# A change to a kernel

A Trainium2 kernel in raw Bass. Each change is traced through the code before it is run; then its result is given, and at the end why.

## The inputs

From the reference program:

~~~python
kernel_name = 'mk_early_fusion_d1_tok_img256_r4_9b449a'
~~~

The reference program's inputs, by name, type and shape:

~~~text
x: float32 [128, 64, 64, 1]
txt: float32 [128, 32, 64]
L0_tok_p_w: float32 [3, 32]
L0_tok_p_b: float32 [32]
L0_tok_fw1: float32 [4, 32, 32, 12, 12, 2]
L0_tok_fw2: float32 [4, 32, 32, 12, 12, 2]
L0_tok_w_w: float32 [4, 32, 32]
L0_tok_w_b: float32 [4, 32]
L0_tok_bn_g: float32 [4, 32]
L0_tok_bn_b: float32 [4, 32]
L0_tok_q_w: float32 [32, 1]
L0_tok_q_b: float32 [1]
L0_attn_E: float32 [64, 256]
L0_attn_Dx: float32 [256, 64]
L0_attn_Dy: float32 [256, 64]
L0_ffn_Wr: float32 [64, 8]
L0_ffn_W1s: float32 [64, 256]
L0_ffn_b1s: float32 [256]
L0_ffn_W2s: float32 [256, 64]
L0_ffn_b2s: float32 [64]
L0_ffn_W1p: float32 [8, 64, 256]
L0_ffn_b1p: float32 [8, 256]
L0_ffn_W2p: float32 [8, 256, 64]
L0_ffn_b2p: float32 [8, 64]
~~~

## The kernel

This version passes the check below. Parts that the changes do not touch are left out, as marked.

~~~python
from contextlib import ExitStack
import numpy as np
import concourse.bass as bass
from concourse import mybir
F32 = mybir.dt.float32
ALU = mybir.AluOpType
ACT = mybir.ActivationFunctionType
AX = mybir.AxisListType
P = 128
S = 64
C = 32
G = P // C
PX = S * S
M1 = M2 = 12
KX = 2 * M1
MODES = M1 * M2
HALF = MODES // 2
CH = 512
NCH = PX // CH
NB = 18
EPS = 1e-5
DECAY = 0.97
Y2, YZ, PAIR, DCZ = 0, 2 * NB + 1, 4 * NB + 2, 4 * NB + 13
ACC = DCZ + 2
def shape_constants():
# ... lines 26 to 30 left out
    row = np.zeros((S, 32))
# ... lines 32 to 47 left out
    for g in range(G):
        for s in range(2):
            for a2 in range(2):
                for r in range(4):
                    for b in range(4):
                        p, x = 32 * g + 16 * a2 + 4 * r + b, 16 * r + 4 * (2 * s + a2) + b
                        c, sn = np.cos(ang * x * kx), np.sin(ang * x * kx)
                        for k in range(2):
                            cols, part = slice(16 * k, 16 * k + M1), slice(M1 * k, M1 * k + M1)
# ... lines 57 to 81 left out
    centred = lin.astype(f) - lin.astype(f).mean()
# ... lines 83 to 103 left out
def at_least(eng, sem, value):
    if isinstance(value, int) and value <= 0:
        return
    eng.wait_ge(sem, value)
def walk(eng, n, body, head=2):
# ... lines 109 to 123 left out
class Semaphores:
    def __init__(self, ctx, nc):
        def sem(name):
            return ctx.enter_context(nc.semaphore(name))
        self.in_a = sem("in_a")
        self.in_b = sem("in_b")
        self.par_in = sem("par_in")
        self.const_in = sem("const_in")
        self.u_in0 = sem("u_in0")
# ... lines 133 to 135 left out
        self.y_in0 = sem("y_in0")
        self.y_in1 = sem("y_in1")
        self.bn_done = sem("bn_done")
        self.tr_done = sem("tr_done")
        self.vt_ready = sem("vt_ready")
        self.fy_done = sem("fy_done")
# ... lines 142 to 144 left out
        self.fx_done = sem("fx_done")
        self.sp_ready = sem("sp_ready")
        self.sp_out0 = sem("sp_out0")
        self.sp_out1 = sem("sp_out1")
        self.w_in = sem("w_in")
# ... lines 150 to 154 left out
        self.y_out0 = sem("y_out0")
        self.y_out1 = sem("y_out1")
        self.ix_done = sem("ix_done")
        self.s_ready = sem("s_ready")
# ... lines 159 to 167 left out
        self.step = sem("step")
        self.aggr = sem("aggr")
        self.pe_step = sem("pe_step")
        self.act_step = sem("act_step")
# ... lines 172 to 210 left out
        self.pj_in = sem("pj_in")
        self.lx_done = sem("lx_done")
        self.lx_ready = sem("lx_ready")
# ... lines 214 to 219 stand in the diff
    nc.gpsimd.sem_clear(sems.range)
    nc.all_engine_barrier()
class Chain:
    def __init__(self, eng, sem, base=0):
        self.eng, self.sem, self.base, self.n = eng, sem, base, 0
    def then(self, ins):
        self.n += 1
        ins.then_inc(self.sem, 1)
        self.eng.wait_ge(self.sem, self.base + self.n)
# ... lines 229 to 260 left out
    rows, turned = slice(64 * k, 64 * k + C), slice(64 * k + C, 64 * k + 2 * C)
# ... lines 262 to 279 left out
def image_phase(nc, sems, K, images, isp, fw, par, d):
    s = sems
    B = K["images"]
    with ExitStack() as ctx:
        def sb(name, shape):
            return ctx.enter_context(nc.sbuf_tensor("im_" + name, shape, F32))
        px, vt, at, sx = sb("u", [P, PX]), sb("vt", [P, G, 1024]), sb("at", [P, 2, C, 32]), sb("sx", [P, 6, B])
        raw, ct, signed = sb("raw", [P, C * MODES]), sb("ct", [P, 2, HALF]), sb("signed", [P, 2, C])
        lift, rows_x, mid, dc = sb("lift", [4, P]), sb("rows", [P, 4]), sb("mid", [P, 2]), sb("dc", [1, B])
        ps = ctx.enter_context(nc.psum_tensor("im_ps", [P, 2, 4, CH], F32))
        gram, wflat, view = K["gram"], K["mixw"][:, :, :].rearrange("p m r -> p (m r)"), spectra(K)
        block = ctx.enter_context(nc.Block())
# ... lines 292 to 336 left out
        def _(pool):
            pool.wait_ge(s.in_b, 16)
            nc.gpsimd.tensor_copy(view[:, :, 1], ct[:, 1].rearrange("p (x e o) -> p e x o", e=6, o=1).broadcast_to([P, 6, M1, B]))\
                .then_inc(s.xm_a, 1)
# ... lines 341 to 443 left out
    B = K["images"]
# ... lines 445 to 456 left out
        rows = slice(C * g, C * g + C)
# ... lines 458 to 461 left out
        rows = slice(C * g, C * g + C)
# ... lines 463 to 488 left out
    ve = nc.vector
    B = K["images"]
# ... lines 491 to 563 left out
def norm_vector(nc, dve, s, K, B, first, scale_bias, w, t, st, ones, ps, between=None):
    ve = nc.vector
# ... lines 566 to 575 left out
        c.then(ve.scalar_tensor_tensor(out=gram[:, 0:1], in0=gram[:, 3:4], scalar=-1.0 / PX, in1=gram[:, 0:1],
                                       op0=ALU.mult, op1=ALU.add))
# ... lines 578 to 603 left out
    c.then(ve.scalar_tensor_tensor(out=t[:, 13:14], in0=t[:, 3:4], scalar=1.0 / PX, in1=K["w_b"][:, 0:1],
                                   op0=ALU.mult, op1=ALU.add))
# ... lines 606 to 641 left out
        block = vt[:, k // 32, C * (k % 32):C * (k % 32) + C]
        ins = nc.tensor.matmul(ps[C * (k % 4):C * (k % 4) + C, :], block, block, start=(k < 4), stop=(k >= P - 4))
    return ins
def modes_window(K, i):
    B = K["images"]
# ... lines 647 to 650 left out
def layer_phase(nc, sems, tag, K, V, n, images, par, fw, layer, scale_bias):
# ... lines 652 to 654 left out
    with ExitStack() as ctx:
        v = ctx.enter_context(nc.sbuf_tensor(f"p_v{tag}", [P, 3, PX], F32))
        vt = ctx.enter_context(nc.sbuf_tensor(f"p_vt{tag}", [P, G, 1024], F32))
        at = ctx.enter_context(nc.sbuf_tensor(f"p_at{tag}", [P, 2, C, 32], F32))
        sp = ctx.enter_context(nc.sbuf_tensor(f"p_sp{tag}", [P, G, 6, 32], F32))
        st = ctx.enter_context(nc.sbuf_tensor(f"p_t{tag}", [P, 2, 16, C, 2], F32))
        yt = ctx.enter_context(nc.sbuf_tensor(f"p_yt{tag}", [P, 6, G, C], F32))
        ps = ctx.enter_context(nc.psum_tensor(f"p_ps{tag}", [P, 2, 4, CH], F32))
# ... lines 663 to 666 left out
        w_in = [s.mixw_in, s.w_tmp, s.mix_low, s.mix_high]
        u_in, u_out = [s.u_in0, s.u_in1], [s.u_out0, s.u_out1, s.u_out2, s.u_in2]
        loads, before = (2, 4) if first else (1, 0)
# ... lines 670 to 680 left out
        block = ctx.enter_context(nc.Block())
# ... lines 682 to 723 left out
        def _(pool):
            for i in range(n - 1):
                pool.wait_ge(s.sp_ready, i + 2)
                for j in range(2):
                    for k in range(2):
                        nc.gpsimd.tensor_copy(view[64 * k:64 * k + 64, :, j, :, G * i:G * i + G],
                                              sp[64 * j:64 * j + 64, :, :, 16 * k:16 * k + M1].rearrange("p g k x -> p k x g"))\
                            .then_inc(s.sx_done, 1)
                pool.wait_ge(s.sx_done, 4 * i + 4)
                if 1 <= i < 1 + PIECES:
                    pool.wait_ge(w_in[(i - 1) % 4], 16 * ((i - 1) // 4 + 1))
                    for piece in range(2 * (i - 1), 2 * (i - 1) + 2):
                        turn_weights(pool, s.w_fix, K, piece)
                    pool.wait_ge(s.w_fix, 4 * i)
# ... lines 738 to 897 left out
def last_phase(nc, sems, K, L, V, n, par, layer, scale_bias, d, h_img, project, spread):
    s = sems
    B = G * n
    NV = 9
    scale, bias = scale_bias
    with ExitStack() as ctx:
        def sb(name, shape):
            return ctx.enter_context(nc.sbuf_tensor("l_" + name, shape, F32))
# ... lines 906 to 908 left out
        ps = ctx.enter_context(nc.psum_tensor("l_ps", [P, 8, CH], F32))
# ... lines 910 to 915 left out
        sy, hb = xf[:, 4 * PX:4 * PX + 16 * B], v[5]
# ... lines 917 to 923 left out
        block = ctx.enter_context(nc.Block())
        @block.gpsimd
        def _(pool):
            nc.gpsimd.memset(L["ones"][:, :], 1.0).then_inc(s.yo_zero, 1)
        @block.sync
        def _(eng):
# ... lines 930 to 950 left out
            hv = h_img.rearrange("n g (r a m) -> (n g) a r m", r=4, a=4)
# ... lines 952 to 1029 left out
            nc.tensor.matmul(ps[:, 7, 1:2], L["ones"][:, :], qs[0:C, 1:2], start=True, stop=True).then_inc(s.wq_done, 1)
# ... lines 1031 to 1082 left out
def operator(nc, ctx, sems, d, h_img):
    B = d["x"].shape[0]
    n = B // G
    layers = d["w_w"].shape[0]
    def sb(name, shape, c=ctx):
        return c.enter_context(nc.sbuf_tensor("k_" + name, shape, F32))
# ... lines 1089 to 1105 left out
    par = {"w_w": d["w_w"], "w_b": d["w_b"], "bn_g": d["bn_g"], "bn_b": d["bn_b"]}
# ... lines 1107 to 1109 left out
    for name, shape in (("lift_px", [P, P]), ("lift_st", [P, 4])):
# ... lines 1111 to 1124 left out
def token_constants(T, D):
    t = np.arange(T)
    gap = t[None, :] - 1 - t[:, None]
    decay = np.where(gap >= 0, np.float64(DECAY) ** np.maximum(gap, 0), 0.0)
    return {"decay": decay.astype(np.float32)}
def norm_statistics(nc, chain, st, w, eps):
    ve = nc.vector
    me, se, mo, so = (st[:, :, j] for j in (1, 2, 4, 5))
    chain.then(ve.tensor_tensor(w[:, 0], me, mo, ALU.add))
    chain.then(ve.tensor_tensor(w[:, 1], me, mo, ALU.subtract))
    chain.then(ve.tensor_tensor(w[:, 2], se, so, ALU.add))
    chain.then(ve.tensor_scalar(w[:, 0], w[:, 0], 0.5, None, ALU.mult))
    chain.then(ve.scalar_tensor_tensor(out=w[:, 1], in0=w[:, 1], scalar=0.25, in1=w[:, 1], op0=ALU.mult, op1=ALU.mult))
    chain.then(ve.scalar_tensor_tensor(out=w[:, 2], in0=w[:, 2], scalar=1.0 / S, in1=eps, op0=ALU.mult, op1=ALU.add))
# ... lines 1139 to 1236 stand in the diff
    for half in range(2):
        rows = slice(D * half, D * half + D)
        eng.dma_start(X["w1"][rows, 0, :], d["W1s"]).then_inc(done, 16)
        eng.dma_start(X["w1"][rows, 1:, :], d["W1p"].rearrange("e d f -> d e f")).then_inc(done, 16)
        eng.dma_start(X["units"][rows, :], d["eye"][0:D, 0:D]).then_inc(done, 16)
    eng.dma_start(X["w2"][:, 0], d["W2s"].rearrange("(t p) d -> p t d", p=P)).then_inc(done, 16)
    for e in range(E):
        eng.dma_start(X["w2"][:, 1 + e], d["W2p"][e].rearrange("(t p) d -> p t d", p=P)).then_inc(done, 16)
    with nc.allow_non_contiguous_dma("biases to partitions"):
# ... lines 1246 to 1274 stand in the diff
                pe.wait_ge(s.vt_ready, i + 1)
                at_least(pe, s.u_in0, 2 * i)
# ... lines 1277 to 1285 stand in the diff
                pe.wait_ge(s.u_in0, 2 * i + 2)
                pe.wait_ge(s.u_in1, 2 * i + 2)
# ... lines 1288 to 1299 stand in the diff
                if i >= 1:
# ... lines 1301 to 1363 stand in the diff
            for sweep in range(5):
                c.then(ve.scalar_tensor_tensor(out=sm[:, 1:T], in0=sg[:, 0:T - 1], scalar=DECAY, in1=us[:, 1:T],
                                               op0=ALU.mult, op1=ALU.add))
                c.then(ve.tensor_scalar(sg[:, :], sm[:, :], 1e12, 1.0, ALU.mult, ALU.min))
# ... lines 1368 to 1377 stand in the diff
        body(k, k % 2, k // 2)
    if n > HEAD + 2:
        with eng.Fori(HEAD // 2, n // 2 - 1) as m:
            body(2 * m, 0, m)
# ... lines 1382 to 1388 stand in the diff
    n, HT, CT = B // NB, 4 * T, NB * T
    READ, VALUE, ROW = (slice(NB * j, NB * j + NB) for j in range(3))
    NORM = 10
    with ExitStack() as ctx:
        def sb(name, shape):
            return ctx.enter_context(nc.sbuf_tensor("at_" + name, shape, F32))
        cf = sb("cf", [P, 2, 2, CT])
        x = sb("x", [P, 2, 2, CT])
        hb = sb("h", [T, 2, NB, D])
        sc = sb("sc", [T, CT])
        lat = sb("lat", [P, 2, HT])
        y = sb("y", [P, 2, CT])
        vr = sb("vr", [T, NB, D])
        e2 = sb("e2", [T, NB, D])
        e2t = sb("e2t", [P, 2, HT])
        le = sb("le", [T, 2, NB, D])
# ... lines 1405 to 1410 stand in the diff
        ps_t = ctx.enter_context(nc.psum_tensor("at_pt", [P, CH], F32))
        ps_y = [ctx.enter_context(nc.psum_tensor(f"at_py{b}", [P, CH], F32)) for b in range(2)]
        ps_v = ctx.enter_context(nc.psum_tensor("at_pv", [T, CH], F32))
        logits = [t[0:T, HT:HT + 4 * 8] for t in (ps_t, ps_l)]
        cf_in, h_in, le_in, e_out = [s.u_in0, s.u_in1], [s.y_in0, s.y_in1], [s.sp_out0, s.sp_out1], [s.u_out0, s.u_out1]
        block = ctx.enter_context(nc.Block())
        def valid(step):
            return not isinstance(step, int) or 0 <= step < n
        def every_second(t, h):
# ... lines 1420 to 1427 stand in the diff
                    for q in range(2):
# ... lines 1429 to 1443 stand in the diff
            gp = nc.gpsimd
            def scale(j, par, r):
                pool.wait_ge(cf_in[par], 32 * r + 32)
# ... lines 1447 to 1460 stand in the diff
        @block.scalar
        def _(act):
            def normed(out, src, par, cols, sem):
# ... lines 1464 to 1467 left out
            def body(k, par, r):
                act.wait_ge(s.aggr, k + 1)
                nc.scalar.activation(w[:, par, 4], w[:, par, 3], ACT.Sqrt).then_inc(s.act_step, 1)
                if valid(k + 1):
                    act.wait_ge(s.t2_done, k + 2)
                    nc.scalar.copy(lat[:, 1 - par, :], ps_l[:, 0:HT]).then_inc(s.a2_ready, 1)
                j = k - 1
                if valid(j):
                    act.wait_ge(s.wq_ready, k + 1)
                    normed(vr, vr, par, VALUE, s.hq_done)
                j = k - 3
                if valid(j):
                    act.wait_ge(s.tt_done, j + 1)
                    at_least(act, e_out[1 - par], 32 * (r - 2 + par))
                    nc.scalar.copy(e2t[:, 1 - par, :], ps_t[:, 0:HT]).then_inc(s.t_ready, 1)
                if valid(k):
                    act.wait_ge(s.ix_done, k + 1)
                    at_least(act, s.hq_ready, k)
                    nc.scalar.copy(vr[:, :, :].rearrange("t b d -> t (b d)"), ps_v[:, :]).then_inc(s.yo_ready, 1)
                if valid(j):
                    act.wait_ge(s.t_ready, j + 1)
                    for h in range(2):
                        act.dma_start(e2t_dram[:, bass.ds(CT * j + HT * h, HT)], e2t[D * h:D * h + D, 1 - par, :]).then_inc(e_out[1 - par], 16)
                j = k - 2
                if valid(j):
                    act.wait_ge(s.wq_ready, k + 1)
                    normed(e2, hb[:, par], par, ROW, s.pw_done)
                j = k - 3
                if valid(j):
                    act.wait_ge(s.um_done, j + 1)
                    for h in range(2):
                        nc.scalar.copy(W["gate"][:, bass.ds(NB * j + 4 * h, 4), :], logits[h].rearrange("p (b e) -> p b e", b=4))\
                            .then_inc(s.sp_ready, 1)
                j = k - 1
                if valid(j):
                    act.wait_ge(s.hq_ready, j + 1)
                    nc.scalar.copy(W["h2"][:, bass.ds(NB * j, NB), :], hb[:, 1 - par]).then_inc(s.uo_ready, 1)
            act.wait_ge(s.t2_done, 1)
            nc.scalar.copy(lat[:, 0, :], ps_l[:, 0:HT]).then_inc(s.a2_ready, 1)
# ... lines 1507 to 1510 left out
        def _(dve):
            ve = nc.vector
            def stats(src, cols, sem):
                for b in range(NB):
                    ve.bn_stats(st[:, cols.start + b, :], src[:, b, :]).then_inc(sem, 1)
            def scan(j, par):
                for q in range(2):
                    dve.wait_ge(s.a_ready, 2 * j + q + 1)
                    at_least(dve, s.fy_done, 2 * (j - 1))
# ... lines 1520 to 1531 stand in the diff
                for h in range(2):
                    dve.wait_ge(s.mix_done, 4 * k + 2 * q + h + 1)
                    ve.scalar_tensor_tensor(out=every_second(y[:, q, :], h), in0=(ps_y, ps_s)[q][h][:, 0:HT].rearrange("p (i t) -> p i t", t=T),
                                            scalar=0.0, in1=every_second(x[:, par, q, :], h), op0=ALU.max, op1=ALU.mult).then_inc(s.mix_low, 1)
            def body(k, par, r):
                if valid(k):
                    dve.wait_ge(s.fx_done, k + 1)
                    stats(ps_a[:, :].rearrange("t (b d) -> t b d", b=NB), READ, s.vt_ready)
                if valid(k - 2):
                    dve.wait_ge(s.hq_ready, k - 1)
                    stats(hb[:, par], ROW, s.st_done)
                if valid(k - 1):
# ... lines 1544 to 1554 stand in the diff
                    dve.wait_ge(s.vt_ready, NB * (k + 1))
                at_least(dve, s.st_done, min(NB * (2 * k - 1), 2 * NB * n) if isinstance(k, int) else NB * (2 * k - 1))
                c = Chain(dve, s.step, NORM * k)
                norm_statistics(nc, c, st, w[:, par], eps[:, :])
                dve.sem_inc(s.aggr, 1)
                c.then(ve.tensor_scalar(eps[:, VALUE], w[:, par, 3, READ], EPS, None, ALU.mult))
                dve.wait_ge(s.act_step, k + 1)
                c.then(ve.reciprocal(w[:, par, 5], w[:, par, 4]))
                c.then(ve.scalar_tensor_tensor(out=w[:, par, 1], in0=w[:, par, 0], scalar=-1.0, in1=w[:, par, 5], op0=ALU.mult, op1=ALU.mult))
                dve.sem_inc(s.wq_ready, 1)
# ... lines 1565 to 1569 left out
            ve.memset(st[:, :, :], 0.0).then_inc(s.w_fix, 1)
            ve.memset(w[:, :, :, :], 1.0).then_inc(s.w_fix, 1)
            ve.memset(eps[:, :], EPS).then_inc(s.w_fix, 1)
            dve.wait_ge(s.w_fix, 3)
# ... lines 1574 to 1580 stand in the diff
            def scores(j, par):
                pe.wait_ge(s.bn_done, 2 * j + 2)
                at_least(pe, s.mix_low, 4 * (j - 1))
                at_least(pe, s.s_ready, 2 * j)
                pe.nop(nofuse=True)
                for q in range(2):
# ... lines 1587 to 1591 left out
                    ins.then_inc(s.fy_done, 1)
            def reads(j, par, r, between):
                pe.wait_ge(le_in[par], 16 * r + 16)
# ... lines 1595 to 1597 left out
                for q in range(2):
                    pe.wait_ge(s.s_ready, 2 * j + q + 1)
# ... lines 1600 to 1614 left out
                    nc.tensor.matmul((ps_y, ps_s)[q][h][:, 0:HT], W["DyT"][rows, P * q:P * q + P], lat[rows, par, :], start=True, stop=True)\
# ... lines 1616 to 1642 left out
                            ins = nc.tensor.matmul(ps_t[D * h:D * h + D, T * i:T * i + T], e2[:, 4 * h + i, :], W["eye"][0:T, 0:T],
                                                   start=True, stop=True)
# ... lines 1645 to 1651 left out
                            ins = nc.tensor.matmul(ps_v[:, D * b:D * b + D], y[:, q, T * b:T * b + T], W["ET"][:, q, :],
                                                   start=(q == 0), stop=(q == 1))
# ... lines 1654 to 1662 left out
                            ins = nc.tensor.matmul(logits[h][:, 8 * i:8 * i + 8], e2t[rows, 1 - par, T * i:T * i + T], W["Wr"][rows, :],
                                                   start=True, stop=True)
# ... lines 1665 to 1668 left out
def gate_phase(nc, sems, W, d, gates):
    s = sems
    T, B, D = W["e"].shape
    E = 8
    with ExitStack() as ctx:
        def sb(name, shape):
            return ctx.enter_context(nc.sbuf_tensor("g_" + name, shape, F32))
# ... lines 1676 to 1682 left out
        pt = [ctx.enter_context(nc.psum_tensor(f"g_pt{b}", [P, CH], F32)) for b in range(2)]
        pb = [ctx.enter_context(nc.psum_tensor(f"g_pb{b}", [T, CH], F32)) for b in range(4)]
        gate = W["gate"]
        block = ctx.enter_context(nc.Block())
# ... lines 1687 to 1695 left out
        def _(eng):
            eng.dma_start(b2s[:, :], d["b2s"].rearrange("(o d) -> o d", o=1).broadcast_to([T, D])).then_inc(s.in_a, 16)
            eng.wait_ge(s.w_fix, 1)
            for b in range(16):
                eng.dma_start(b2[E * b:E * b + E, b, :], d["b2p"]).then_inc(s.w_in, 16)
            store_gates(eng, 0, s.y_out0)
        @block.gpsimd
        def _(pool):
            nc.gpsimd.memset(b2[:, :, :], 0.0).then_inc(s.w_fix, 1)
        @block.scalar
        def _(act):
            act.wait_ge(s.aggr, 1)
            nc.scalar.activation(p[:, :, :], q[:, :, :], ACT.Exp).then_inc(s.act_step, 1)
            store_gates(act, 1, s.y_out1)
        @block.tensor
        def _(pe):
            pe.wait_ge(s.w_in, 256)
            pe.wait_ge(s.aggr, 2)
            for t in range(B // 16):
                at_least(pe, s.vt_ready, t - 1)
                nc.tensor.transpose(pt[t % 2][:, 0:T], gate[:, 16 * t:16 * t + 16, :].rearrange("p b e -> p (b e)"),
                                    W["eye"][0:T, 0:T]).then_inc(s.tr_done, 1)
                pe.wait_ge(s.vt_ready, t + 1)
                at_least(pe, s.st_done, 2 * t - 2)
                for hh in range(2):
                    ins = nc.tensor.matmul(pb[2 * (t % 2) + hh][:, :], mt[:, t, :],
                                           b2[:, 8 * hh:8 * hh + 8, :].rearrange("p b d -> p (b d)"), start=True, stop=True)
                ins.then_inc(s.fx_done, 1)
        @block.vector
        def _(dve):
# ... lines 1726 to 1754 left out
            h2 = W["h2"]
# ... lines 1756 to 1766 left out
def expert_phase(nc, sems, W, X, out, e2t_dram, gates):
    s = sems
    T, B, D = W["e"].shape
    E, NB = 8, 4
    n, CT = B // NB, NB * T
    TILES = 2 * (E + 1)
    with ExitStack() as ctx:
        def sb(name, shape, dt=F32):
            return ctx.enter_context(nc.sbuf_tensor("x_" + name, shape, dt))
        w1, w2, b1, units = X["w1"], X["w2"], X["b1"], X["units"]
        et = sb("et", [P, 2, CT])
# ... lines 1778 to 1784 left out
        block = ctx.enter_context(nc.Block())
# ... lines 1786 to 1807 left out
        def _(act):
            def body(i, par, r, last):
                for j in range(TILES):
                    t = TILES * i + j
                    act.wait_ge(s.fy_done, t + 1)
                    if j % 2 == 0 and not (isinstance(i, int) and i == 0 and j < 6):
                        act.wait_ge(s.fx_done, (E + 1) * i + j // 2 - 2)
                    nc.scalar.activation(ht[:, j % 6, :], ps_h[(2 * par + j) % 4][:, 0:CT], ACT.Gelu,
                                         bias=b1[:, j // 2, j % 2:j % 2 + 1]).then_inc(s.a_ready, 1)
            walk(act, n, body)
# ... lines 1818 to 1849 left out
        def _(pe):
# ... lines 1851 to 1864 left out
            def outputs(i, par, e):
# ... lines 1866 to 1877 left out
                ins.then_inc(s.fx_done, 1)
            def turn(i, par):
                pe.wait_ge(s.s_ready, i + 1)
# ... lines 1881 to 1899 left out
def tokens(nc, ctx, sems, d, h_img, out):
    B, L, D = d["txt"].shape
    T = S + L
    def sb(name, shape, c=ctx):
# ... lines 1904 to 1935 stand in the diff
    expert_phase(nc, sems, W, X, out, e2t_dram, gates)
    end_phase(nc, sems)
def program(nc, d, out):
    B = d["x"].shape[0]
    h_img = nc.dram_tensor("image_rows", (B // G, G, PX), F32).ap()
    with ExitStack() as ctx:
        sems = Semaphores(ctx, nc)
        with ExitStack() as c:
            operator(nc, c, sems, d, h_img)
        tokens(nc, ctx, sems, d, h_img, out)
# ... lines 1946 to 1948 left out
def kernel(**inputs):
# ... lines 1950 to 1954 left out
    B, L, D = inputs["txt"].shape
# ... lines 1956 to 1965 left out
~~~

## The check

Each version is built for the chip and then run in the instruction-level simulator with its race detector on. The run must end, and the outputs must be finite and agree with the reference within bounds. A version can fail by a data race, a semaphore race, a deadlock, NaN or inf, wrong values, a read of memory that it has not written, or a refusal by the build. The simulator fills memory that was never written with NaN and refuses most reads of bytes that still belong to an earlier tile. The race detector takes semaphore waits and drains, with what follows from them, as order. Queue order serves between TensorE's matmuls and transposes, except in the row-tile case below; on another engine it does not order a compute instruction's write after an earlier compute instruction's read, whatever the distance. It also counts as data races, when nothing orders them, two engines on one PSUM bank and 32-partition quadrant, reads included; two matmuls from different row tiles of one tiling mode into one bank and quadrant; and two Pool instructions in which different Q7 cores both read or both write the same 16 partitions, the cores being counted from each operand's start partition. A wait on an engine's compute instruction covers its earlier compute instructions. Most reads of SBUF or PSUM bytes last written under another tensor's name are refused, padding included.

## Change 1, to the kernel above

~~~diff
--- before.py
+++ after.py
@@ -214,6 +214,19 @@
         self.lx_out = sem("lx_out")
         self.lx_in = sem("lx_in")
         self.wq_ready = sem("wq_ready")
+        self.eye_in = sem("eye_in")
+        self.dx_in = sem("dx_in")
+        self.dy_in = sem("dy_in")
+        self.dx_ready = sem("dx_ready")
+        self.dy_ready = sem("dy_ready")
+        self.dx_turned = sem("dx_turned")
+        self.dy_turned = sem("dy_turned")
+        self.dxt_ready = sem("dxt_ready")
+        self.scale_ready = sem("scale_ready")
+        self.scale_turned = sem("scale_turned")
+        self.sums_in = sem("sums_in")
+        self.coef_ready = sem("coef_ready")
+        self.dk_ready = sem("dk_ready")
         self.px_done = sem("px_done")
         self.range = range(self.in_a.num, self.px_done.num + 1)
 def end_phase(nc, sems):
@@ -1139,98 +1152,6 @@
     chain.then(ve.tensor_tensor(w[:, 3], w[:, 1], w[:, 2], ALU.add))
 def spread_over(ap, D):
     return ap.rearrange("p (n o) -> p n o", o=1).broadcast_to([ap.shape[0], ap.shape[1], D])
-def token_norm_phase(nc, sems, W, h_img, txt, d, le_dram):
-    s = sems
-    h = W["e"]
-    T, B, D = h.shape
-    halves = (slice(0, B // 2), slice(B // 2, B))
-    with ExitStack() as ctx:
-        le = ctx.enter_context(nc.sbuf_tensor("t_le", [T, B, D], F32))
-        w = ctx.enter_context(nc.sbuf_tensor("t_w", [T, 6, B], F32))
-        raw = ctx.enter_context(nc.sbuf_tensor("t_raw", [P, 2, 2, D], F32))
-        rawy = ctx.enter_context(nc.sbuf_tensor("t_rawy", [P, 2, 2, D], F32))
-        rowy = ctx.enter_context(nc.sbuf_tensor("t_rowy", [P, 4], F32))
-        rawe = ctx.enter_context(nc.sbuf_tensor("t_rawe", [D, 2, P], F32))
-        ps = ctx.enter_context(nc.psum_tensor("t_ps", [P, 6, P], F32))
-        block = ctx.enter_context(nc.Block())
-        @block.sync
-        def _(eng):
-            for half, done in zip(halves, (s.in_a, s.in_b)):
-                eng.dma_start(h[0:S, half], h_img.rearrange("n g (t d) -> t (n g) d", d=D)[:, half]).then_inc(done, 16)
-                eng.dma_start(h[S:T, half], txt.rearrange("b t d -> t b d")[:, half]).then_inc(done, 16)
-            for side in range(2):
-                eng.dma_start(raw[:, :, side], d["Dx"].rearrange("(q p) d -> p q d", p=P)).then_inc(s.w_in, 16)
-                eng.dma_start(rawy[:, :, side], d["Dy"].rearrange("(q p) d -> p q d", p=P)).then_inc(s.w_in, 16)
-            eng.dma_start(rawe[:, :, :], d["E"].rearrange("d (q n) -> d q n", q=2)).then_inc(s.w_in, 16)
-            eng.dma_start(W["decay"][:, :], d["decay"]).then_inc(s.const_in, 16)
-            eng.wait_ge(s.const_in, 16)
-            for g, half in enumerate(halves):
-                eng.wait_ge(s.aggr, 7 + g)
-                eng.dma_start(le_dram[:, half], le[:, half, :]).then_inc(s.y_out0, 16)
-            eng.wait_ge(s.y_out0, 32)
-        @block.tensor
-        def _(pe):
-            pe.wait_ge(s.w_in, 80)
-            pe.wait_ge(s.wq_ready, 1)
-            for q in range(2):
-                nc.tensor.transpose(ps[:, q, :], raw[:, q].rearrange("p h d -> p (h d)"), W["eye"][:, :])
-            for q in range(2):
-                nc.tensor.transpose(ps[:, 2 + q, :], rawy[:, q].rearrange("p h d -> p (h d)"), W["eye"][:, :])
-            for q in range(2):
-                ins = nc.tensor.transpose(ps[:, 4 + q, 0:D], rawe[:, q, :], W["eye"][0:D, 0:D])
-            ins.then_inc(s.pe_step, 1)
-        @block.scalar
-        def _(act):
-            for g, half in enumerate(halves):
-                act.wait_ge(s.aggr, 1 + g)
-                nc.scalar.activation(le[:, half], h[:, half], ACT.Square).then_inc(s.act_step, 1)
-            for g, half in enumerate(halves):
-                act.wait_ge(s.aggr, 3 + g)
-                nc.scalar.activation(w[:, 4, half], w[:, 3, half], ACT.Sqrt).then_inc(s.act_step, 1)
-            for g, half in enumerate(halves):
-                act.wait_ge(s.aggr, 5 + g)
-                nc.scalar.activation(w[:, 5, half], w[:, 2, half], ACT.Sqrt).then_inc(s.act_step, 1)
-        @block.vector
-        def _(dve):
-            ve = nc.vector
-            c = Chain(dve, s.step)
-            c.then(ve.memset(W["ones"][:, :], 1.0))
-            rows = rawy[:, :, :, :].rearrange("p q h d -> p (q h) d")
-            dve.wait_ge(s.w_in, 80)
-            c.then(ve.tensor_reduce(rowy[:, :], rows, AX.X, ALU.add))
-            c.then(ve.tensor_scalar(rowy[:, :], rowy[:, :], 1.0 / D, None, ALU.mult))
-            c.then(ve.tensor_tensor(rows, rows, spread_over(rowy[:, :], D), ALU.subtract))
-            dve.sem_inc(s.wq_ready, 1)
-            dve.wait_ge(s.pe_step, 1)
-            c.then(ve.tensor_copy(W["DxT"][:, :], ps[:, 0:2, :].rearrange("p q n -> p (q n)")))
-            c.then(ve.tensor_copy(W["DyT"][:, :], ps[:, 2:4, :].rearrange("p q n -> p (q n)")))
-            c.then(ve.tensor_copy(W["ET"][:, :, :], ps[:, 4:6, 0:D]))
-            for half, done in zip(halves, (s.in_a, s.in_b)):
-                dve.wait_ge(done, 32)
-                c.then(ve.tensor_reduce(w[:, 0, half], h[:, half], AX.X, ALU.add))
-                c.then(ve.tensor_scalar(w[:, 0, half], w[:, 0, half], 1.0 / D, None, ALU.mult))
-                c.then(ve.tensor_tensor(h[:, half], h[:, half], spread_over(w[:, 0, half], D), ALU.subtract))
-                dve.sem_inc(s.aggr, 1)
-            for g, half in enumerate(halves):
-                dve.wait_ge(s.act_step, 1 + g)
-                c.then(ve.tensor_reduce(w[:, 3, half], le[:, half], AX.X, ALU.add))
-                c.then(ve.tensor_scalar(w[:, 3, half], w[:, 3, half], 1.0 / D, EPS, ALU.mult, ALU.add))
-                dve.sem_inc(s.aggr, 1)
-            for g, half in enumerate(halves):
-                w1, w2, w3 = (w[:, j, half] for j in (1, 2, 3))
-                dve.wait_ge(s.act_step, 3 + g)
-                c.then(ve.reciprocal(w1, w[:, 4, half]))
-                c.then(ve.tensor_scalar(w3, w3, EPS, None, ALU.subtract))
-                c.then(ve.tensor_tensor(w2, w1, w1, ALU.mult))
-                c.then(ve.tensor_tensor(w2, w2, w3, ALU.mult))
-                c.then(ve.tensor_scalar(w2, w2, EPS, None, ALU.add))
-                dve.sem_inc(s.aggr, 1)
-                c.then(ve.tensor_tensor(h[:, half], h[:, half], spread_over(w1, D), ALU.mult))
-            for g, half in enumerate(halves):
-                dve.wait_ge(s.act_step, 5 + g)
-                c.then(ve.reciprocal(w[:, 3, half], w[:, 5, half]))
-                c.then(ve.tensor_tensor(le[:, half], h[:, half], spread_over(w[:, 3, half], D), ALU.mult))
-                dve.sem_inc(s.aggr, 1)
 def expert_weights(nc, eng, X, d, done):
     D = d["Wr"].shape[0]
     E = X["w1"].shape[1] - 1
@@ -1246,29 +1167,41 @@
         eng.dma_start(X["b1"][:, 0, :], d["b1s"].rearrange("(t p) -> p t", p=P)).then_inc(done, 16)
         eng.dma_start(X["b1"][:, 1:, :].rearrange("p e t -> p (e t)"), d["b1p"].rearrange("e (t p) -> p (e t)", p=P)).then_inc(done, 16)
     return 16 * (6 + 1 + E + 2)
-def update_phase(nc, sems, W, X, d, usum):
+def update_phase(nc, sems, W, X, d, h_img, txt, usum, coef):
     s = sems
-    T, B, D = W["e"].shape
+    h = W["e"]
+    T, B, D = h.shape
     n, CT = B // 8, 4 * T
+    quarters = [slice(B // 4 * g, B // 4 * g + B // 4) for g in range(4)]
+    rows_in = (s.in_a, s.in_b, s.y_in0, s.y_in1)
     with ExitStack() as ctx:
-        et = ctx.enter_context(nc.sbuf_tensor("up_et", [P, 2, CT], F32))
-        row = ctx.enter_context(nc.sbuf_tensor("up_row", [P, n // 2, CT], F32))
+        def sb(name, shape):
+            return ctx.enter_context(nc.sbuf_tensor("up_" + name, shape, F32))
+        et = sb("et", [P, 2, CT])
+        row = sb("row", [P, n // 2, CT])
+        rawx, rawy, rawe = sb("rawx", [P, 2, 2, D]), sb("rawy", [P, 2, 2, D]), sb("rawe", [D, 2, P])
+        mid = sb("mid", [P, 2, 4])
+        st, w, eps = sb("st", [T, B, 6]), sb("w", [T, 7, B]), sb("eps", [T, B])
+        dxt, ones = sb("dxt", [P, 2 * P]), sb("ones", [P, 32])
+        rt, us, sg, sm, cf = sb("rt", [B, T]), sb("us", [B, T]), sb("sg", [B, T]), sb("sm", [B, T]), sb("cf", [B, 2, T])
         pt = ctx.enter_context(nc.psum_tensor("up_t", [P, 2, CH], F32))
         pu = ctx.enter_context(nc.psum_tensor("up_u", [P, 2, 2, CH], F32))
         pr = ctx.enter_context(nc.psum_tensor("up_r", [P, 2, CH], F32))
         block = ctx.enter_context(nc.Block())
-        def tokens_of(i, h, q):
-            return W["x"][:, q, :].rearrange("p (i r h t) -> p i h r t", r=4, h=2, t=T)[:, i, h]
+        def tokens_of(i, side, q):
+            return W["x"][:, q, :].rearrange("p (i r h t) -> p i h r t", r=4, h=2, t=T)[:, i, side]
         def image_pairs(t):
             return t.rearrange("p (r t) -> p r t", r=4)
         @block.tensor
         def _(pe):
             def turned(i):
+                if i % 4 == 0:
+                    pe.wait_ge(rows_in[i // 4], 32)
                 at_least(pe, s.vt_ready, i - 1)
                 pe.nop(nofuse=True)
                 for r in range(4):
                     at = 8 * i + 2 * r
-                    ins = nc.tensor.transpose(pt[:, i % 2, T * r:T * r + T], W["e"][:, at:at + 2, :].rearrange("t b d -> t (b d)"),
+                    ins = nc.tensor.transpose(pt[:, i % 2, T * r:T * r + T], h[:, at:at + 2, :].rearrange("t b d -> t (b d)"),
                                               W["eye"][0:T, 0:T])
                 ins.then_inc(s.tr_done, 1)
             def products(i):
@@ -1277,9 +1210,9 @@
                 at_least(pe, s.u_in1, 2 * i)
                 pe.nop(nofuse=True)
                 for q in range(2):
-                    for h in range(2):
-                        rows = slice(D * h, D * h + D)
-                        ins = nc.tensor.matmul(pu[:, h, q, 0:CT], W["DxT"][rows, P * q:P * q + P], et[rows, i % 2, :],
+                    for side in range(2):
+                        rows = slice(D * side, D * side + D)
+                        ins = nc.tensor.matmul(pu[:, side, q, 0:CT], dxt[rows, P * q:P * q + P], et[rows, i % 2, :],
                                                start=True, stop=True)
                 ins.then_inc(s.fy_done, 1)
             def sums(i):
@@ -1288,12 +1221,24 @@
                 at_least(pe, s.sp_ready, i // 2 - 1)
                 pe.nop(nofuse=True)
                 for q in range(2):
-                    for h in range(2):
-                        at = 32 * (2 * (i % 2) + h)
-                        ins = nc.tensor.matmul(image_pairs(pr[at:at + 32, i // 2 % 2, 0:CT]), W["ones"][:, :], tokens_of(i, h, q),
+                    for side in range(2):
+                        at = 32 * (2 * (i % 2) + side)
+                        ins = nc.tensor.matmul(image_pairs(pr[at:at + 32, i // 2 % 2, 0:CT]), ones[:, :], tokens_of(i, side, q),
                                                start=(q == 0), stop=(q == 1))
                 ins.then_inc(s.fx_done, 1)
+            pe.wait_ge(s.eye_in, 16)
+            pe.wait_ge(s.dx_ready, 1)
+            for q in range(2):
+                ins = nc.tensor.transpose(pu[:, 0, q, CT:CH], rawx[:, q].rearrange("p h d -> p (h d)"), W["eye"][:, :])
+            ins.then_inc(s.dx_turned, 1)
+            pe.wait_ge(s.dy_ready, 1)
+            for q in range(2):
+                nc.tensor.transpose(pr[:, q, 0:P], rawy[:, q].rearrange("p h d -> p (h d)"), W["eye"][:, :])
+            for q in range(2):
+                ins = nc.tensor.transpose(pr[:, q, P:P + D], rawe[:, q, :], W["eye"][0:D, 0:D])
+            ins.then_inc(s.dy_turned, 1)
             turned(0)
+            pe.wait_ge(s.dxt_ready, 1)
             for i in range(n):
                 if i + 1 < n:
                     turned(i + 1)
@@ -1301,63 +1246,91 @@
                     sums(i - 1)
                 products(i)
             sums(n - 1)
+            pe.wait_ge(s.scale_ready, 1)
+            pe.wait_ge(s.sp_ready, n // 2)
+            nc.tensor.transpose(pr[:, 0, 0:T], w[:, 5, :], W["eye"][0:T, 0:T]).then_inc(s.scale_turned, 1)
         @block.scalar
         def _(act):
-            for i in range(n):
-                act.wait_ge(s.fy_done, i + 1)
-                for q in range(2):
-                    nc.scalar.activation(tokens_of(i, 0, q), image_pairs(pu[:, 0, q, 0:CT]), ACT.Relu).then_inc(s.u_in0, 1)
-        @block.vector
-        def _(dve):
-            ve = nc.vector
+            for side in range(2):
+                act.dma_start(rawx[:, :, side], d["Dx"].rearrange("(q p) d -> p q d", p=P)).then_inc(s.dx_in, 16)
+            act.dma_start(W["eye"][:, :], d["eye"]).then_inc(s.eye_in, 16)
+            for side in range(2):
+                act.dma_start(rawy[:, :, side], d["Dy"].rearrange("(q p) d -> p q d", p=P)).then_inc(s.dy_in, 16)
+            act.dma_start(rawe[:, :, :], d["E"].rearrange("d (q n) -> d q n", q=2)).then_inc(s.dy_in, 16)
+            act.dma_start(W["decay"][:, :], d["decay"]).then_inc(s.const_in, 16)
+            for half in range(2):
+                act.dma_start(W["Wr"][D * half:D * half + D, :], d["Wr"]).then_inc(s.const_in, 16)
             def turned_out(i):
-                dve.wait_ge(s.tr_done, i + 1)
-                at_least(dve, s.fy_done, i - 1)
-                ve.tensor_copy(et[:, i % 2, :], pt[:, i % 2, 0:CT]).then_inc(s.vt_ready, 1)
-            def sums_out(j):
-                dve.wait_ge(s.fx_done, 2 * j + 2)
-                ve.tensor_copy(row[:, j, :], pr[:, j % 2, 0:CT]).then_inc(s.sp_ready, 1)
+                act.wait_ge(s.tr_done, i + 1)
+                at_least(act, s.fy_done, i - 1)
+                nc.scalar.copy(et[:, i % 2, :], pt[:, i % 2, 0:CT]).then_inc(s.vt_ready, 1)
             turned_out(0)
             for i in range(n):
                 if i + 1 < n:
                     turned_out(i + 1)
+                act.wait_ge(s.fy_done, i + 1)
+                for q in range(2):
+                    nc.scalar.activation(tokens_of(i, 0, q), image_pairs(pu[:, 0, q, 0:CT]), ACT.Relu).then_inc(s.u_in0, 1)
+            act.wait_ge(s.aggr, 1)
+            nc.scalar.activation(w[:, 4], w[:, 3], ACT.Sqrt).then_inc(s.act_step, 1)
+            act.wait_ge(s.aggr, 2)
+            nc.scalar.activation(w[:, 4], w[:, 2], ACT.Sqrt).then_inc(s.act_step, 1)
+        @block.vector
+        def _(dve):
+            ve = nc.vector
+            c = Chain(dve, s.step)
+            def centred(raw, k):
+                rows = raw[:, :, :, :].rearrange("p q h d -> p (q h) d")
+                c.then(ve.tensor_reduce(mid[:, k, :], rows, AX.X, ALU.add))
+                c.then(ve.tensor_scalar(mid[:, k, :], mid[:, k, :], 1.0 / D, None, ALU.mult))
+                return ve.tensor_tensor(rows, rows, spread_over(mid[:, k, :], D), ALU.subtract)
+            def stats(i):
+                if i % 4 == 0:
+                    dve.wait_ge(rows_in[i // 4], 32)
+                for b in range(8 * i, 8 * i + 8):
+                    ve.bn_stats(st[:, b, :], h[:, b, :]).then_inc(s.bn_done, 1)
+            def sums_out(j):
+                dve.wait_ge(s.fx_done, 2 * j + 2)
+                ve.tensor_copy(row[:, j, :], pr[:, j % 2, 0:CT]).then_inc(s.sp_ready, 1)
+            c.then(ve.memset(ones[:, :], 1.0))
+            c.then(ve.memset(eps[:, :], EPS))
+            dve.wait_ge(s.dx_in, 32)
+            centred(rawx, 0).then_inc(s.dx_ready, 1)
+            dve.wait_ge(s.dy_in, 48)
+            centred(rawy, 1).then_inc(s.dy_ready, 1)
+            dve.wait_ge(s.dx_turned, 1)
+            ve.tensor_copy(dxt[:, :].rearrange("p (q n) -> p q n", q=2), pu[:, 0, :, CT:CH]).then_inc(s.dxt_ready, 1)
+            dve.wait_ge(s.dy_turned, 1)
+            c.then(ve.tensor_copy(W["DyT"][:, :].rearrange("p (q n) -> p q n", q=2), pr[:, :, 0:P]))
+            c.then(ve.tensor_copy(W["ET"][:, :, :], pr[:, :, P:P + D]))
+            stats(0)
+            for i in range(n):
                 dve.wait_ge(s.fy_done, i + 1)
                 for q in range(2):
                     ve.tensor_scalar(tokens_of(i, 1, q), image_pairs(pu[:, 1, q, 0:CT]), 0.0, None, ALU.max).then_inc(s.u_in1, 1)
                 if i >= 2 and i % 2 == 0:
                     sums_out(i // 2 - 1)
+                if i + 1 < n:
+                    stats(i + 1)
+            dve.wait_ge(s.bn_done, B)
+            norm_statistics(nc, c, st, w, eps[:, :])
+            dve.sem_inc(s.aggr, 1)
+            c.then(ve.tensor_scalar(w[:, 0], w[:, 3], EPS, None, ALU.subtract))
             sums_out(n // 2 - 1)
-        @block.sync
-        def _(eng):
-            loaded = expert_weights(nc, eng, X, d, s.w_in)
-            eng.wait_ge(s.sp_ready, n // 2)
-            rows = usum.rearrange("(j c r h) t -> c h j r t", c=2, r=4, h=2)
-            for c in range(2):
-                for h in range(2):
-                    at = 32 * (2 * c + h)
-                    eng.dma_start(rows[c, h:h + 1], row[at:at + 1].rearrange("p j (r t) -> p j r t", r=4)).then_inc(s.y_out0, 16)
-            eng.wait_ge(s.y_out0, 64)
-            eng.wait_ge(s.w_in, loaded)
-def decay_phase(nc, sems, usum, coef):
-    s = sems
-    B, T = usum.shape
-    with ExitStack() as ctx:
-        us = ctx.enter_context(nc.sbuf_tensor("d_us", [B, T], F32))
-        sg = ctx.enter_context(nc.sbuf_tensor("d_sg", [B, T], F32))
-        sm = ctx.enter_context(nc.sbuf_tensor("d_sm", [B, T], F32))
-        cf = ctx.enter_context(nc.sbuf_tensor("d_cf", [B, 2, T], F32))
-        block = ctx.enter_context(nc.Block())
-        @block.sync
-        def _(eng):
-            eng.dma_start(us[:, :], usum).then_inc(s.in_a, 16)
-            eng.wait_ge(s.aggr, 1)
-            eng.dma_start(coef.rearrange("q b t -> b q t"), cf[:, :, :]).then_inc(s.y_out0, 16)
-            eng.wait_ge(s.y_out0, 16)
-        @block.vector
-        def _(dve):
-            ve = nc.vector
-            c = Chain(dve, s.step)
-            dve.wait_ge(s.in_a, 16)
+            dve.wait_ge(s.act_step, 1)
+            ve.reciprocal(w[:, 5], w[:, 4]).then_inc(s.scale_ready, 1)
+            dve.wait_ge(s.scale_ready, 1)
+            c.then(ve.tensor_tensor(w[:, 1], w[:, 5], w[:, 5], ALU.mult))
+            c.then(ve.tensor_tensor(w[:, 1], w[:, 1], w[:, 0], ALU.mult))
+            c.then(ve.tensor_scalar(w[:, 2], w[:, 1], EPS, None, ALU.add))
+            dve.sem_inc(s.aggr, 1)
+            dve.wait_ge(s.scale_turned, 1)
+            c.then(ve.tensor_copy(rt[:, :], pr[:, 0, 0:T]))
+            dve.wait_ge(s.act_step, 2)
+            c.then(ve.reciprocal(w[:, 6], w[:, 4]))
+            c.then(ve.tensor_tensor(W["rho"][:, :], w[:, 5], w[:, 6], ALU.mult))
+            dve.wait_ge(s.sums_in, 16)
+            c.then(ve.tensor_tensor(us[:, :], us[:, :], rt[:, :], ALU.mult))
             c.then(ve.tensor_tensor_scan(sg[:, :], us[:, :], us[:, :], 0.0, ALU.max, ALU.max))
             c.then(ve.tensor_scalar(sg[:, :], sg[:, :], 0.0, None, ALU.is_gt))
             c.then(ve.tensor_copy(sm[:, 0:1], us[:, 0:1]))
@@ -1368,10 +1341,29 @@
             c.then(ve.scalar_tensor_tensor(out=sm[:, 1:T], in0=sg[:, 0:T - 1], scalar=DECAY, in1=us[:, 1:T],
                                            op0=ALU.mult, op1=ALU.add))
             c.then(ve.tensor_scalar(sm[:, :], sm[:, :], 1e-12, None, ALU.max))
-            c.then(ve.reciprocal(cf[:, 0, :], sm[:, :]))
-            c.then(ve.tensor_scalar(cf[:, 1, :], cf[:, 0, :], DECAY, None, ALU.mult))
+            c.then(ve.reciprocal(sg[:, :], sm[:, :]))
+            c.then(ve.tensor_scalar(cf[:, 1, :], sg[:, :], DECAY, None, ALU.mult))
             c.then(ve.memset(cf[:, 1, 0:1], 0.0))
-            dve.sem_inc(s.aggr, 1)
+            ve.tensor_tensor(cf[:, 0, :], sg[:, :], rt[:, :], ALU.mult).then_inc(s.coef_ready, 1)
+        @block.sync
+        def _(eng):
+            for g, part in enumerate(quarters):
+                eng.dma_start(h[0:S, part], h_img.rearrange("n g (t d) -> t (n g) d", d=D)[:, part]).then_inc(rows_in[g], 16)
+                eng.dma_start(h[S:T, part], txt.rearrange("b t d -> t b d")[:, part]).then_inc(rows_in[g], 16)
+            loaded = expert_weights(nc, eng, X, d, s.w_in)
+            eng.wait_ge(s.sp_ready, n // 2)
+            rows = usum.rearrange("(j c r h) t -> c h j r t", c=2, r=4, h=2)
+            for k in range(2):
+                for side in range(2):
+                    at = 32 * (2 * k + side)
+                    eng.dma_start(rows[k, side:side + 1], row[at:at + 1].rearrange("p j (r t) -> p j r t", r=4)).then_inc(s.y_out0, 16)
+            eng.wait_ge(s.y_out0, 64)
+            eng.dma_start(us[:, :], usum).then_inc(s.sums_in, 16)
+            eng.wait_ge(s.coef_ready, 1)
+            eng.dma_start(coef.rearrange("q b t -> b q t"), cf[:, :, :]).then_inc(s.y_out1, 16)
+            eng.wait_ge(s.w_in, loaded)
+            eng.wait_ge(s.const_in, 48)
+            eng.wait_ge(s.y_out1, 16)
 HEAD = 6
 def ticks(eng, n, body):
     for k in range(HEAD):
@@ -1382,7 +1374,7 @@
             body(2 * m + 1, 1, m)
     for k in range(max(HEAD, n - 2), n + 3):
         body(k, k % 2, k // 2)
-def attention_phase(nc, sems, W, h_img, txt, coef, le_dram, e2t_dram):
+def attention_phase(nc, sems, W, coef, e2t_dram):
     s = sems
     T, B, D = W["e"].shape
     NB = 8
@@ -1405,6 +1397,7 @@
         st = sb("st", [T, 3 * NB, 6])
         w = sb("w", [T, 2, 6, 3 * NB])
         eps = sb("eps", [T, 3 * NB])
+        dk = sb("dk", [T, 2, NB, T])
         ps_s = [ctx.enter_context(nc.psum_tensor(f"at_ps{b}", [P, CH], F32)) for b in range(2)]
         ps_a = ctx.enter_context(nc.psum_tensor("at_pa", [T, CH], F32))
         ps_l = ctx.enter_context(nc.psum_tensor("at_pl", [P, CH], F32))
@@ -1420,8 +1413,8 @@
             return t.rearrange("p (i h t) -> p h i t", h=2, t=T)[:, h]
         @block.sync
         def _(eng):
-            hv = h_img.rearrange("(n a) g (t d) -> n t (a g) d", a=NB // G, d=D)
-            tv = txt.rearrange("(n b) t d -> n t b d", b=NB)
+            def rows_of(k):
+                return W["h2"][:, bass.ds(NB * k, NB), :]
             def body(k, par, r):
                 if valid(k):
                     at_least(eng, s.bn_done, 2 * (k - 1))
@@ -1429,15 +1422,14 @@
                         eng.dma_start(cf[:, par, q, :], coef[q].rearrange("(n o b) t -> n o (b t)", o=1, b=NB)[k]
                                       .broadcast_to([P, CT])).then_inc(cf_in[par], 16)
                     at_least(eng, s.fx_done, k - 1)
-                    eng.dma_start(le[:, par], le_dram[:, bass.ds(NB * k, NB), :]).then_inc(le_in[par], 16)
+                    eng.dma_start(le[:, par], rows_of(k)).then_inc(le_in[par], 16)
                 j = k - 3
                 if valid(j):
                     at_least(eng, s.uo_ready, j - 1)
                     eng.nop(nofuse=True)
                     at_least(eng, s.pw_done, j - 1)
                     eng.nop(nofuse=True)
-                    eng.dma_start(hb[0:S, 1 - par], hv[j]).then_inc(h_in[1 - par], 16)
-                    eng.dma_start(hb[S:T, 1 - par], tv[j]).then_inc(h_in[1 - par], 16)
+                    eng.dma_start(hb[:, 1 - par], rows_of(j)).then_inc(h_in[1 - par], 16)
             ticks(eng, n, body)
         @block.gpsimd
         def _(pool):
@@ -1447,14 +1439,21 @@
                 for q in range(2):
                     xq = W["x"][:, q, bass.ds(CT * j, CT)]
                     gp.tensor_tensor(xq, xq, cf[:, par, 0, :], ALU.mult).then_inc(s.a_ready, 1)
+            def weighted(j, par):
+                decay = W["decay"][:, :].rearrange("s (o t) -> s o t", o=1).broadcast_to([T, NB, T])
+                at_least(pool, s.s_ready, 2 * (j - 1))
+                gp.tensor_tensor(dk[:, par], decay, spread_over(W["rho"][:, bass.ds(NB * j, NB)], T), ALU.mult).then_inc(s.dk_ready, 1)
             def body(k, par, r):
                 if valid(k + 2):
                     scale(k + 2, par, r + 1)
+                    weighted(k + 2, par)
                 j = k - 1
                 if valid(j):
-                    pool.wait_ge(h_in[1 - par], 32 * (r + par))
+                    pool.wait_ge(h_in[1 - par], 16 * (r + par))
                     pool.wait_ge(s.hq_done, j + 1)
                     gp.tensor_tensor(hb[:, 1 - par], hb[:, 1 - par], vr[:, :, :], ALU.add).then_inc(s.hq_ready, 1)
+            weighted(0, 0)
+            weighted(1, 1)
             scale(0, 0, 0)
             scale(1, 1, 0)
             ticks(pool, n, body)
@@ -1520,12 +1519,12 @@
                     at_least(dve, s.mix_low, 4 * (j - 1))
                     ve.tensor_tensor_scan(x[:, par, q, :], cf[:, par, 1, :], W["x"][:, q, bass.ds(CT * j, CT)], 0.0,
                                           ALU.mult, ALU.add).then_inc(s.bn_done, 1)
-            def decay_scores(j, q):
-                decay = W["decay"][:, :].rearrange("s (o t) -> s o t", o=1).broadcast_to([T, 4, T])
+            def decay_scores(j, par, q):
+                dve.wait_ge(s.dk_ready, j + 1)
                 dve.wait_ge(s.fy_done, 2 * j + q + 1)
                 at_least(dve, s.fx_done, j)
                 ve.tensor_tensor(sc[:, HT * q:HT * q + HT].rearrange("s (b t) -> s b t", b=4),
-                                 ps_s[q][0:T, 0:HT].rearrange("s (b t) -> s b t", b=4), decay, ALU.mult)\
+                                 ps_s[q][0:T, 0:HT].rearrange("s (b t) -> s b t", b=4), dk[:, par, 4 * q:4 * q + 4, :], ALU.mult)\
                     .then_inc(s.s_ready, 1)
             def outputs(k, par, q):
                 at_least(dve, s.ix_done, k)
@@ -1544,11 +1543,11 @@
                     dve.wait_ge(s.yo_ready, k)
                     stats(vr, VALUE, s.st_done)
                 if valid(k + 1):
-                    decay_scores(k + 1, 0)
+                    decay_scores(k + 1, 1 - par, 0)
                 if valid(k):
                     outputs(k, par, 0)
                 if valid(k + 1):
-                    decay_scores(k + 1, 1)
+                    decay_scores(k + 1, 1 - par, 1)
                 at_least(dve, s.hq_done, k - 2)
                 at_least(dve, s.pw_done, k - 3)
                 if valid(k):
@@ -1574,7 +1573,7 @@
             scan(0, 0)
             scan(1, 1)
             for q in range(2):
-                decay_scores(0, q)
+                decay_scores(0, 0, q)
             ticks(dve, n, body)
         @block.tensor
         def _(pe):
@@ -1904,32 +1903,18 @@
         return c.enter_context(nc.sbuf_tensor("w_" + name, shape, F32))
     usum = nc.dram_tensor("update_sums", (B, T), F32).ap()
     coef = nc.dram_tensor("state_coefficients", (2, B, T), F32).ap()
-    le_dram = nc.dram_tensor("normed_rows", (T, B, D), F32).ap()
     e2t_dram = nc.dram_tensor("expert_inputs", (D, B * T), F32).ap()
     gates = nc.dram_tensor("expert_weights", (8, B, T), F32).ap()
     W = {"gate": sb("gate", [T, B, 8]), "Wr": sb("Wr", [P, 8]), "eye": sb("eye", [P, P]), "h2": sb("h2", [T, B, D])}
     W["e"] = W["h2"]
     E, F = d["W1p"].shape[0], d["W1p"].shape[2]
     X = {"w1": sb("w1", [P, E + 1, F]), "w2": sb("w2", [P, E + 1, 2, D]), "b1": sb("b1", [P, E + 1, 2]), "units": sb("units", [P, D])}
-    with nc.Block() as block:
-        @block.sync
-        def _(eng):
-            for half in range(2):
-                eng.dma_start(W["Wr"][D * half:D * half + D, :], d["Wr"]).then_inc(sems.const_in, 16)
-            eng.dma_start(W["eye"][:, :], d["eye"]).then_inc(sems.const_in, 16)
-            eng.wait_ge(sems.const_in, 48)
-    end_phase(nc, sems)
     with ExitStack() as c:
-        for name, shape in (("DxT", [P, 2 * P]), ("DyT", [P, 2 * P]), ("ET", [P, 2, D]), ("decay", [T, T]), ("ones", [P, 32])):
+        for name, shape in (("DyT", [P, 2 * P]), ("ET", [P, 2, D]), ("decay", [T, T]), ("rho", [T, B]), ("x", [P, 2, B * T])):
             W[name] = sb(name, shape, c)
-        token_norm_phase(nc, sems, W, h_img, d["txt"], d, le_dram)
+        update_phase(nc, sems, W, X, d, h_img, d["txt"], usum, coef)
         end_phase(nc, sems)
-        W["x"] = sb("x", [P, 2, B * T], c)
-        update_phase(nc, sems, W, X, d, usum)
-        end_phase(nc, sems)
-        decay_phase(nc, sems, usum, coef)
-        end_phase(nc, sems)
-        attention_phase(nc, sems, W, h_img, d["txt"], coef, le_dram, e2t_dram)
+        attention_phase(nc, sems, W, coef, e2t_dram)
         end_phase(nc, sems)
     gate_phase(nc, sems, W, d, gates)
     end_phase(nc, sems)
~~~

### Trace

1. Hunks in diff order.
   - Semaphores: thirteen names before `px_done`.
   - `token_norm_phase`: removed.
   - `update_phase`: loads `h`, `eye`, `decay` and `Wr`; new tiles `rawx`, `rawy`, `rawe`, `mid`, `st`, `w`, `dxt`, `rt`, `us`, `cf`; transposes into `pu` and `pr`; ACT takes `turned_out`; `decay_phase` is merged in.
   - `attention_phase`: `le` and `hb` are loaded from `W["h2"]`; Pool builds `dk`; `h_in` waits halve.
   - `tokens`: first Block, `le_dram`, `DxT` and `ones` go; `rho` is added and `x` moves up.

2. Semaphores. `self.range` runs from `in_a.num` to `px_done.num + 1`, and the new ones come before `px_done`. One per line gives roughly 105, below the 256 the Trainium skill states. Closed.

3. Shapes. `pu[:, 0, q, CT:CH]` takes a 128-column transpose, so CT = 384 and T = 96. `rt[:, :]` [B, T] copies `pr[:, 0, 0:T]` with 128 rows, so B = 128 and n = 16. `ps_v` gives 8·D = 512, so D = 64. These agree with S = 64 plus 32 text rows.

4. Space, attention phase, bytes per partition.
   - F = 256 from two tiles per expert. Outer tiles: gate 4096, Wr 32, eye 512, h2 32768, w1 9216, w2 4608, b1 72, units 256 = 51560.
   - Middle: DyT 1024, ET 512, decay 384, rho 512, x 98304 = 100736.
   - Phase: cf 12288, x 12288, hb 4096, sc 3072, lat 3072, y 6144, vr 2048, e2 2048, e2t 3072, le 4096, st 576, w 1152, eps 96, dk 6144 = 60192.
   - Total 212488, against 224 − 16 = about 208 KiB, or about 212,800. It fits with about 300 bytes over. The SBUF page gives 208 as approximate, so this is close. Update adds about 29 KB to 152296 and is clear. PSUM in update is 2+4+2 = 8 banks.

5. Start of update. PE waits `eye_in` 16 and `dx_ready` 1; DVE waits `dx_in` 32 (two DMAs) and runs `centred(rawx, 0)`, whose last instruction increments `dx_ready`. The transposes land in pu banks (0,q). DVE copies them after `dx_turned`. Could `products(0)` overwrite or collide? PE has `pe.wait_ge(s.dxt_ready, 1)` first. Closed.

6. `pr` holds DyT at 0:128 and ET at 128:192 of each bank. `sums(0)` writes `pr` next; is the DVE copy finished? It waits `u_in1` ≥ 2, raised by DVE relus that follow both copies, each closed by `c.then`. The K=128 and K=64 transposes share a bank, but they are of different tiling modes, so the row-tile rule stated for the check does not name them. Neither accumulates, and clearing bits leaves data, per the PSUM page. Closed.

7. Loop by hand. PE i=0: `turned(1)`, `products(0)` (vt_ready 1). ACT: `turned_out(0)`, `turned_out(1)` (tr_done 2), then fy_done 1 and two relus. i=1: `turned(2)` needs vt_ready 1, `sums(0)` needs u_in0 and u_in1 at 2, `products(1)` needs vt_ready 2. At i=7, `turned(8)` waits `rows_in[2]` 32 for images 64–95, vt_ready 7. ACT overwrites `et[i % 2]` only at fy_done ≥ i−1, which covers products(i−2). Last: `sums(15)`, fx_done 16, then `sums_out(7)`, sp_ready 8. No cycle, as `stats` waits only for loads.

8. Statistics tail. `bn_done` 128 precedes `norm_statistics`. ACT writes `w[:, 4]` after aggr 1; DVE reads it after act_step 1. The second Sqrt overwrites `w[:, 4]` after aggr 2, which DVE raises after waiting `scale_ready`, so the reciprocal has finished reading. `w[:, 5]` is not rewritten. PE's transpose into `pr[:, 0, 0:T]` waits sp_ready 8, so no DVE read of that bank is open. `rt` waits `scale_turned`. Closed.

9. Sums and coefficients. `us` loads after `y_out0` 64. `cf[:, 0]` is last and raises `coef_ready`; everything before it is chained. Final waits: w_in, const_in 48 = decay 16 + Wr 32, y_out1 16. All DMAs are covered.

10. Is the algebra kept? Centred Dx removes a row's mean; rstd is positive, so relu commutes with it. Sums are multiplied by `rt`, and `cf[:, 0]` = rt/sm restores the scale on x; `cf[:, 1]` stays DECAY/sm. `w[:, 2]` = rstd²·var + EPS as before, and rho = rstd1·rstd2 goes onto source row s through `dk`. Raw `le` keeps row means: does that survive? The read result gets `stats(ps_a…, READ)`, whose variance is free of that weighted mean, and `centred(rawy, 1)` takes the mean out of the product with `DyT`. Its variance goes into `eps[:, VALUE]` through `w[:, par, 3, READ]`, for the VALUE norm. `hb` was raw from `h_img` and `txt`, and `h2` now holds the same raw rows.

11. `h2` is overwritten by ACT in `nc.scalar.copy(W["h2"][:, bass.ds(NB * j, NB), :], hb[:, 1 - par])`. Could that precede the loads of rows j? It waits `hq_ready` j+1; Pool's add waited `h_in` for that row block, so the hb load has landed. The le load precedes through `le_in`, PE, `fx_done`, DVE statistics and the chain into `vr` and `hq_done`. Other blocks are disjoint rows. Closed.

12. `h_in` counts. k=1 (par 1, r 0): j=0, wait 16, one load. k=2 (par 0, r 1): j=1, wait 16 on the other buffer. k=9 (par 1, r 4): j=8, fifth load, 80. Correct. A second load in a buffer waits `uo_ready` j−1, so two never share the count in flight.

13. `dk`. `weighted(0, 0)`, `weighted(1, 1)` skip the wait; `weighted(2)` waits s_ready 2, raised by both `decay_scores(0)`. Middle: `weighted(8)` waits 14 = all of j=6, same slot. Last: k=13, j=15, waits 28. DVE waits `dk_ready` j+1, counted in order. Slot: `decay_scores(k + 1, 1 - par, q)` matches parity of j.

14. Does Pool now block itself into a cycle? At tick k it needs `decay_scores(k)`, in DVE tick k−1, whose printed Pool needs are hq_ready k−2 and earlier scales. Pool's add k−1 comes later and is not among them. Some PE tick lines are left out, but `scores` prints only bn_done, mix_low and s_ready. Pool operands all start at partition 0, so each core keeps its own partitions; SBUF only. Closed.

15. Removed names. `DxT` and `W["ones"]` appear in no printed later line; `Wr`, `eye`, `decay` have loads waited on before the phase ends.

16. Weighing: no ordering, value or deadlock fault stands. The riskiest new access is the reading of `W["h2"]` that ACT later overwrites, closed by `pool.wait_ge(h_in[1 - par], 16 * (r + par))`. The remaining doubt is the space margin of about 300 bytes. The forecast is a pass.

Verdict before the run: it passes the check (chance of passing: 77 in 100).

### Result

The version passed the check. It also gave the right result on a Trainium2 chip.

## Why change 1 passed

A near version failed with a data race:

~~~text
PsumBankConflict: PSUM bank conflict (core 0): DVE READ(up_t) and the earlier PE WRITE(up_t) both use PSUM bank 0, partitions 0-31, and nothing orders them: the earlier instruction is PE instruction #40442 and engine DVE is only synchronized with PE instructions through #40438.
Prior Instruction I-10928 :  PE Matmult out=[dt.float32@up_t_set+288:[[1024, 128], [1, 96]]] in=[dt.float32@w_eye_set:[[128, 96], [1, 96]], dt.float32@w_h2_set+384:[[8192, 96], [1, 128]]] start_tensor_calc=True stop_tensor_calc=True is_transpose=True tile_size=(128, 128) tile_position=(0, 0)  update:S[tr_done]++1
[cut]
~~~

From that version to this one:

~~~diff
--- before.py
+++ after.py
@@ -1234,7 +1234,7 @@
             pe.wait_ge(s.dy_ready, 1)
             for q in range(2):
-                nc.tensor.transpose(pu[:, 1, q, CT:CH], rawy[:, q].rearrange("p h d -> p (h d)"), W["eye"][:, :])
+                nc.tensor.transpose(pr[:, q, 0:P], rawy[:, q].rearrange("p h d -> p (h d)"), W["eye"][:, :])
             for q in range(2):
-                ins = nc.tensor.transpose(pt[:, q, CT:CT + D], rawe[:, q, :], W["eye"][0:D, 0:D])
+                ins = nc.tensor.transpose(pr[:, q, P:P + D], rawe[:, q, :], W["eye"][0:D, 0:D])
             ins.then_inc(s.dy_turned, 1)
             turned(0)
@@ -1302,6 +1302,6 @@
             ve.tensor_copy(dxt[:, :].rearrange("p (q n) -> p q n", q=2), pu[:, 0, :, CT:CH]).then_inc(s.dxt_ready, 1)
             dve.wait_ge(s.dy_turned, 1)
-            c.then(ve.tensor_copy(W["DyT"][:, :].rearrange("p (q n) -> p q n", q=2), pu[:, 1, :, CT:CH]))
-            c.then(ve.tensor_copy(W["ET"][:, :, :], pt[:, :, CT:CT + D]))
+            c.then(ve.tensor_copy(W["DyT"][:, :].rearrange("p (q n) -> p q n", q=2), pr[:, :, 0:P]))
+            c.then(ve.tensor_copy(W["ET"][:, :, :], pr[:, :, P:P + D]))
             stats(0)
             for i in range(n):
~~~

The easiest place to break is the hand-off of PSUM banks from the start-up transposes to the main loop. DVE copies `DyT` and `ET` out of PSUM after `dy_turned`, while PE goes straight on to `turned(0)`.

In the near version `ET` stood in `pt[:, q, CT:CT + D]`. PE issued `turned(0)` directly after `ins.then_inc(s.dy_turned, 1)`; its `at_least(pe, s.vt_ready, i - 1)` is empty at i = 0, and its remaining wait, on `rows_in[0]`, concerns loads. The message names DVE READ(up_t) against PE WRITE(up_t) in bank 0. I-10928 writes at offset 288 = 3·96, the last transpose of `turned(0)`; the reader is the `ET` copy, the only DVE read of `pt`, since ACT does `turned_out`. Disjoint columns do not help: the check and the PSUM page both forbid two engines on one bank and quadrant unordered.

Now both results stand in `pr`. The next PE write there is `sums(0)`, behind `pe.wait_ge(s.u_in1, 2 * i + 2)`. Those increments come from DVE relus that follow both `c.then` copies. `products(0)` may start after `dxt_ready`, which DVE raises before the `DyT` copy; with `DyT` no longer in `pu[:, 1, …]`, that is harmless. The near version likely had this second conflict too, though its message does not name it.

The trace in hindsight. Step 6 decided it: it asked whether `sums(0)` could overwrite `pr` too early and closed that with `u_in1` ≥ 2, a wait that stood in the near version too, but not before the first loop write to `pt`. Step 5 rightly closed `dxt` with `dxt_ready`. Step 14's list of Pool needs left out `dk_ready`; `weighted(k)` raises it before Pool tick k, so the conclusion stands. The space sum recounts to 212488 bytes, about 300 below about 212,800, and the build settles that doubt.

Step 16 ranked the `W["h2"]` overwrite as riskiest, whereas the near version broke at the PSUM hand-off.

Step 2's "roughly 105" semaphores, the part of step 11 that runs through PE, and step 14's absence of a cycle rested partly on left-out lines; step 6's "different tiling modes" was a guess. The pass supports their outcomes; for the chip, the correct run there speaks only for the runs made.

To carry over. When start-up results are parked in spare columns of PSUM banks that a loop reuses, check for each bank that the first loop write by PE waits for something raised after the other engine's copy; disjoint columns do not separate them.
